# A change to a kernel

A Trainium2 kernel in raw Bass. Each change is traced through the code before it is run; then its result is given, and at the end why.

## The inputs

The reference program's inputs, by name, type and shape:

~~~text
x: float32 [512, 512]
src: int32 [8192]
dst: int32 [8192]
edge_attr_8: float32 [8192, 8]
L0_gnn_Wq: float32 [512, 512]
L0_gnn_bq: float32 [512]
L0_gnn_Wk: float32 [512, 512]
L0_gnn_bk: float32 [512]
L0_gnn_Wv: float32 [512, 512]
L0_gnn_bv: float32 [512]
L0_gnn_Wo: float32 [512, 512]
L0_gnn_bo: float32 [512]
L0_gnn_ln1_g: float32 [512]
L0_gnn_ln1_b: float32 [512]
L0_gnn_ln2_g: float32 [512]
L0_gnn_ln2_b: float32 [512]
L0_gnn_W1: float32 [512, 1024]
L0_gnn_b1: float32 [1024]
L0_gnn_W2: float32 [1024, 512]
L0_gnn_b2: float32 [512]
L1_gnn_W_l: float32 [512, 512]
L1_gnn_b_l: float32 [512]
L1_gnn_W_r: float32 [512, 512]
L1_gnn_gamma: float32 [512]
L1_gnn_beta: float32 [512]
L2_gnn_W1: float32 [512, 1024]
L2_gnn_b1: float32 [1024]
L2_gnn_W2: float32 [1024, 512]
L2_gnn_b2: float32 [512]
L3_gnn_eps: float32 []
L3_gnn_W1: float32 [512, 512]
L3_gnn_b1: float32 [512]
L3_gnn_W2: float32 [512, 512]
L3_gnn_b2: float32 [512]
L3_gnn_gamma: float32 [512]
L3_gnn_beta: float32 [512]
~~~

## The kernel

This version passes the check below. Parts that the changes do not touch are left out, as marked.

~~~python
from collections import namedtuple
from contextlib import ExitStack
import concourse.bass as bass
from concourse import mybir
ALU = mybir.AluOpType
ACT = mybir.ActivationFunctionType
AX = mybir.AxisListType
F32 = mybir.dt.float32
F32R = mybir.dt.float32r
BF16 = mybir.dt.bfloat16
F16 = mybir.dt.float16
I32 = mybir.dt.int32
U16 = mybir.dt.uint16
P = 128
N = 512
D = 512
F = 1024
H = 8
DH = D // H
E = 8192
NT = N // P
FT = F // P
ET = E // P
BW = 14
NBK = -(-N // BW)
KW = H + 1
BROWS = BW * KW
SLOTS = 100
GROUP = 4
NG = SLOTS // GROUP
RING = 2
ACC = 4
# ... lines 33 to 39 left out
HIGHEST = 3e38
UNITS = NT * H // 2
HELD = 8
# ... lines 43 to 51 left out
def gnn_kernel(nc, x, src, dst, bias, eps, cols, rows, wq, wk, wv, wo, w1_0, w2_0,
               wl_t, wr_t, w1_2, w2_2, w1_3t, w2_3t, out):
    ctx = ExitStack()
    with ctx:
        def sb(name, shape, dt=F32):
            return ctx.enter_context(nc.sbuf_tensor(name, shape, dt))
# ... lines 58 to 61 left out
        def sem(name):
            return ctx.enter_context(nc.semaphore(name))
        def k_major(w):
            return w.rearrange("(k p) n -> p k n", p=P)
        ident = sb("ident", [P, P])
        x_sb, x_sb_r = sb_rounded("x_sb", [P, NT, D])
        h_sb, h_sb_r = sb_rounded("h_sb", [P, NT, D])
        z_sb, z_sb_r = sb_rounded("z_sb", [P, NT, D])
# ... lines 70 to 83 left out
        before = sb("before", [P, P])
        loop_i = sb("loop_i", [P, P])
        ones = sb("ones", [P, P])
# ... lines 87 to 95 left out
        rows_u = sb("rows_u", [1, SLOTS], U16)
        rounds_i = sb("rounds_i", [1, 1], I32)
        zero_c = sb("zero_c", [P, 1])
        zero_b = sb("zero_b", [P, 2], BF16)
        top_c = sb("top_c", [H, 1])
        low_col = sb("low_col", [P, NT, H])
        deg = sb("deg", [P, NT])
# ... lines 103 to 108 stand in the diff
        shift = sb("shift", [P, NT])
        bn_mean = sb("bn_mean", [P, NT])
        rsum = sb("rsum", [P, NT, 4])
        dinv_c = sb("dinv_c", [P, NT])
        rcnt_sb = sb("rcnt_sb", [P, N])
        def both(view, full, rounded):
# ... lines 115 to 143 left out
        by_head = big[:, :, :].rearrange("p (t k) n -> p t k n", k=KW)
        counts = by_head[:, :, H, :]
        warm = ident_b[:, :].unsqueeze(1).broadcast_to([P, N // P, P])
        no_edge = t_sb
        q_hi, q_lo, k_lo = x_sb_r, q_t_r, k_t_r
# ... lines 149 to 161 stand in the diff
        wide_at = both(lambda a: a[:, :, :], wide, wide_r)
        wide_lo = both(lambda a: a[:, 1:3, :, :].rearrange("p s t n -> p (s t) n"), wslot, wslot_r)
        c1_hi, c1_lo = both(lambda a: a[:, :, :], q_t, q_t_r), both(lambda a: a[:, :, :], k_t, k_t_r)
        c2_hi = t_lo
        c2_lo = both(lambda a: a[:, 0, :, :], wslot, wslot_r)
# ... lines 167 to 170 left out
        def colp(name, t):
            a, _ = COLS[name]
            return col[:, a + t:a + t + 1]
        def rowp(name):
            return row_bc[:, ROWS.index(name), :]
        acc = ctx.enter_context(nc.psum_tensor("acc", [P, ACC * N], F32))
        bank = [acc[:, i * N:(i + 1) * N] for i in range(ACC)]
        bank += [ctx.enter_context(nc.psum_tensor(f"bank{i}", [P, N], F32)) for i in range(ACC, 8)]
        S = {name: sem(name) for name in (
# ... lines 180 to 186 left out
            "eps_column", "ln_var", "ln_std", "ln_coef", "h_ready", "z_ready",
            "bias_top", "bias_turned", "bias_column", "bias_spread", "bias_low", "lows_mm", "lows_ready", "weights_exp", "turned", "t_ready",
            "meets_ready", "ranks_mm", "ranks_ready", "ends_mm", "ends_ready", "rounds_ready", "slots_ready", "slots_mm",
            "picks_ready", "rows_ready", "picks_mm", "weights_mm", "weights_read", "round_steps", "built", "pair_mm", "pair_steps",
            "evacuated", "staged", "b_out0", "b_out1", "b_out2", "c2_in", "qkv_mm",
# ... lines 192 to 198 stand in the diff
        parts, made = {}, {"hi_scalar": 0, "lo_vector": 0}
        for name, tiles in (("att", NT), ("ff_in", NT), ("ff_mid", FT), ("h1", NT), ("h1_t", NT), ("mean", NT), ("y", NT),
                            ("gcn_in", NT), ("gcn_mid", FT), ("gcn_out", NT), ("h3", NT), ("gin_in", NT),
                            ("gin_mid", NT)):
            hi_by, lo_by = "scalar", "vector"
# ... lines 204 to 211 left out
        def block_parts(n):
            b = NBK - 1 - n
            first, last = b * BW, min((b + 1) * BW, N)
# ... lines 215 to 223 left out
        def _(sp):
            for t in range(NT):
                sp.dma_start(x_sb[:, t, :], x[t * P:(t + 1) * P, :]).then_inc(S[f"x_in{t}"], 16)
# ... lines 227 to 244 left out
            sp.wait_ge(S["st_mm"], UNITS)
            sp.dma_start(c2, counts).then_inc(S["c2_in"], 16)
            for t in range(NT):
                sp.dma_start(x_sb[:, t, :], x[t * P:(t + 1) * P, :]).then_inc(S["x_again"], 16)
            sp.wait_ge(S["c2_in"], 16)
            sp.wait_ge(S["pv_mm"], 2 * NT)
            def load(name, matrix, half=None):
                to = weights[name][0].full
                if half is not None:
                    to = to[:, half * NT:(half + 1) * NT, :]
                elif matrix.shape[1] == F:
                    to = to.rearrange("p (k a) n -> p k (a n)", a=2)
                sp.dma_start(to, k_major(matrix)).then_inc(S[name + "_in"], 16)
            load("w1_0", w1_0)
            load("w2_0", w2_0)
            sp.wait_ge(S["ff1_mm"], FT)
            load("w_lr", wl_t, 0)
            load("w_lr", wr_t, 1)
            sp.wait_ge(S["ff2_mm"], NT)
# ... lines 264 to 274 left out
        def _(pool):
# ... lines 276 to 280 left out
            nc.gpsimd.affine_select(out=ident[:, :], in_=ident[:, :], compare_op=ALU.not_equal, fill=1.0,
                                    base=0, pattern=[[-1, P]], channel_multiplier=1).then_inc(S["consts"], 1)
# ... lines 283 to 291 left out
        def _(act):
# ... lines 293 to 298 left out
            def ln_std(n, t):
                act.wait_ge(S["ln_var"], n * NT + t + 1)
                nc.scalar.activation(std[:, t:t + 1], mv[:, t, 1:2], ACT.Sqrt, bias=eps_c[:, 0:1]
                                     ).then_inc(S["ln_std"], 1)
            def twice(name, t, whole, hi, source, function, done, between=None, **kw):
                nc.scalar.activation(hi.rounded[:, t, :], source, function, **kw).then_inc(S[parts[name][0]], 1)
                if between:
                    between()
                nc.scalar.activation(whole.full[:, t, :], source, function, **kw).then_inc(S[done], 1)
            def ln_relu_parts(n, name, whole, hi, done, ahead=False):
                for t in range(NT):
                    if t == 0 or not ahead:
                        ln_std(n, t)
                    act.wait_ge(S["ln_coef"], n * NT + t + 1)
                    twice(name, t, whole, hi, x_sb[:, t, :], ACT.Relu, done,
                          between=(lambda: ln_std(n, t + 1)) if ahead and t < NT - 1 else None,
                          bias=shift[:, t:t + 1], scale=rstd[:, t:t + 1])
            def ln_relu(n, to, done):
                for t in range(NT):
                    ln_std(n, t)
                    act.wait_ge(S["ln_coef"], n * NT + t + 1)
                    nc.scalar.activation(to[:, t, :], x_sb[:, t, :], ACT.Relu, bias=shift[:, t:t + 1],
                                         scale=rstd[:, t:t + 1]).then_inc(S[done], 1)
            def weight_hi(name, q):
                part = slice(q * FT // 4, (q + 1) * FT // 4)
                lo, hi = weights[name]
                nc.scalar.copy(hi.rounded[:, part, :], lo.full[:, part, :]).then_inc(S[name + "_hi"], 1)
            def to_t(done, banks, to=t_sb, gain=None, offset=None):
                for t in range(NT):
                    act.wait_ge(S["turned"], done + t + 1)
# ... lines 329 to 331 left out
                    nc.scalar.activation(to[:, t, :], bank[banks + t][:, :], ACT.Identity, **kw
                                         ).then_inc(S["t_ready"], 1)
            act.wait_ge(S["eps_column"], 1)
            act.sem_inc(S["evacuated"], ACC)
            def ln_stds(n):
                act.wait_ge(S["ln_var"], n * NT + NT)
                nc.scalar.activation(std[:, :], mv[:, :, 1], ACT.Sqrt, bias=eps_c[:, 0:1]).then_inc(S["ln_std"], NT)
# ... lines 339 to 344 left out
            nc.scalar.activation(std[:, 0:1], eps_c[:, :], ACT.Sqrt).then_inc(S["scalar_order"], 1)
            act.wait_ge(S["scalar_order"], 2)
            ln_stds(0)
            act.wait_ge(S["ln_coef"], NT)
            for t in range(NT):
                nc.scalar.activation(h_sb[:, t, :], x_sb[:, t, :], ACT.Relu, bias=shift[:, t:t + 1],
                                     scale=rstd[:, t:t + 1]).then_inc(S["h_ready"], 1)
# ... lines 352 to 355 left out
            for b in range(NBK):
# ... lines 357 to 367 left out
                else:
                    nc.scalar.copy(a, zero_c[0:BROWS, :].broadcast_to([BROWS, N])).then_inc(S["evacuated"], 1)
            nc.scalar.activation(std[:, 0:1], zero_c[:, :], ACT.Exp).then_inc(S["scalar_order"], 1)
            def counts_out(t):
                act.wait_ge(S["c2_turned"], t + 1)
# ... lines 373 to 376 left out
            for n in range(UNITS):
# ... lines 378 to 380 left out
                for a in range(2):
                    i, h = 2 * n + a, 2 * (n % 4) + a
                    e = held_e[:, i % HELD, :]
                    act.wait_ge(S["lows_found"], i + 1)
                    nc.scalar.activation(e, e, ACT.Exp, bias=low_col[:, n // 4, h:h + 1], scale=-1.0
                                         ).then_inc(S["e_ready"], 1)
            def hi_part(name, t, hi, source, function=ACT.Copy, **kw):
                nc.scalar.activation(hi.rounded[:, t, :], source, function, **kw).then_inc(S[parts[name][0]], 1)
            act.wait_ge(S["wo_in"], 16)
            for t in range(NT):
                nc.scalar.copy(c1_hi.rounded[:, t, :], t_lo.full[:, t, :]).then_inc(S["wo_hi"], 1)
# ... lines 392 to 397 stand in the diff
                    act.wait_ge(S["w1_0_in"], 16)
# ... lines 399 to 414 stand in the diff
                if f < 4:
                    weight_hi("w2_0", f)
            ln_relu_parts(3, "h1", h_at, z_at, "h_ready")
            for t in range(NT):
                act.wait_ge(S["turned"], 3 * NT + t + 1)
                hi_part("h1_t", t, t_at, bank[4 + t][:, :])
# ... lines 421 to 424 left out
            for q in range(4):
                weight_hi("w1_2", q)
            for t in range(NT):
                act.wait_ge(S["bn_var"], t + 1)
                nc.scalar.activation(std[:, t:t + 1], mv[:, t, 1:2], ACT.Sqrt, bias=eps_c[:, 0:1]
                                     ).then_inc(S["bn_std"], 1)
# ... lines 431 to 437 stand in the diff
            for f in range(FT):
                act.wait_ge(S["gcn1_mm"], f + 1)
                twice("gcn_mid", f, wide_lo, wide_at, bank[f][:, :], ACT.Relu, "gcn1_ready", bias=colp("b1_2", f))
            for t in range(NT):
                act.wait_ge(S["gcn2_mm"], t + 1)
                hi_part("gcn_out", t, spare_at, bank[t][:, :], scale=dinv_c[:, t:t + 1])
# ... lines 444 to 453 left out
        def _(dve):
            order = [0]
            def link(ins):
                order[0] += 1
                ins.then_inc(S["vector_order"], 1)
                dve.wait_ge(S["vector_order"], order[0])
            def mark(ins):
                order[0] += 1
                ins.then_inc(S["vector_order"], 1)
            def settle():
                dve.wait_ge(S["vector_order"], order[0])
            def split_lo(name, t, whole, hi, lo=None, ready=None):
                hi_by, before_hi, lo_by, _ = parts[name]
                dve.wait_ge(S[hi_by], before_hi + t + 1)
                if ready:
                    dve.wait_ge(S[ready[0]], ready[1] + t + 1)
                to = whole if lo is None else lo
                nc.vector.tensor_tensor(to.rounded[:, t, :], whole.full[:, t, :], hi.rounded[:, t, :].bitcast(F32),
                                        ALU.subtract).then_inc(S[lo_by], 1)
            def rest_of(name, t, source, hi, lo, scale=None):
                hi_by, before_hi, lo_by, _ = parts[name]
                dve.wait_ge(S[hi_by], before_hi + t + 1)
                if scale is None:
                    ins = nc.vector.tensor_tensor(lo.rounded[:, t, :], source, hi.rounded[:, t, :].bitcast(F32),
                                                  ALU.subtract)
                else:
                    ins = nc.vector.scalar_tensor_tensor(out=lo.rounded[:, t, :], in0=source, scalar=scale,
# ... lines 481 to 483 left out
            def weight_hi(name, q):
                part = slice(q * FT // 4, (q + 1) * FT // 4)
                lo, hi = weights[name]
                nc.vector.tensor_copy(hi.rounded[:, part, :], lo.full[:, part, :]).then_inc(S[name + "_hi"], 1)
            def weight_lo(name, q, after):
                part = slice(q * FT // 4, (q + 1) * FT // 4)
                lo, hi = weights[name]
                dve.wait_ge(S[name + "_hi"], after)
                nc.vector.tensor_tensor(lo.rounded[:, part, :], lo.full[:, part, :], hi.rounded[:, part, :].bitcast(F32),
                                        ALU.subtract).then_inc(S[name + "_lo"], 1)
            def moments(t, source, done):
                link(nc.vector.bn_stats(stats[:, t, :], source[:, t, :]))
                nc.vector.bn_aggr(mv[:, t, :], stats[:, t, :]).then_inc(S[done], 1)
            def ln_coef(n, t, divided=False):
                c = slice(t, t + 1)
                dve.wait_ge(S["ln_std"], n * NT + t + 1)
                link(nc.vector.reciprocal(rstd[:, c], std[:, c]))
                if divided:
                    link(nc.vector.tensor_tensor(rstd[:, c], rstd[:, c], dinv_c[:, c], ALU.mult))
                nc.vector.scalar_tensor_tensor(out=shift[:, c], in0=mv[:, t, 0:1], scalar=-1.0, in1=rstd[:, c],
                                               op0=ALU.mult, op1=ALU.mult).then_inc(S["ln_coef"], 1)
# ... lines 505 to 612 left out
            def qkv_out(n):
                t = n % NT
                dve.wait_ge(S["qkv_mm"], n + 1)
                if n < 2 * NT:
# ... lines 617 to 620 left out
                    ins = nc.vector.scalar_tensor_tensor(out=lo[:, t, :], in0=bank[4 + t][:, :], scalar=b,
                                                         in1=hi[:, t, :].bitcast(F32), op0=ALU.add,
                                                         op1=ALU.subtract)
                else:
                    ins = nc.vector.tensor_tensor(v_sb[:, t, :, 0:DH],
# ... lines 626 to 689 left out
            def edges_out(m):
                source = bank[4][:, :] if m == 0 else c1[:, m, :]
                dve.wait_ge(*((S["c2_turned"], 1) if m == 0 else (S["c1_ready"], 2 if m == 1 else m + 1)))
                nc.vector.tensor_scalar(no_edge[:, m, :], source, 0.0, NO_EDGE, ALU.is_equal, ALU.mult
                                        ).then_inc(S["no_edge_ready"], 1)
            def lowest(n):
# ... lines 696 to 698 left out
                for a in range(2):
# ... lines 700 to 702 left out
                    nc.vector.tensor_tensor_reduce(
                        out=held_e[:, i % HELD, :], in0=bank[2 * (n % 2) + a][:, :], in1=no_edge[:, m, :],
                        scale=-DH ** -0.5, scalar=HIGHEST, op0=ALU.add, op1=ALU.min,
                        accum_out=low_col[:, m, h:h + 1]).then_inc(S["lows_found"], 1)
# ... lines 707 to 714 left out
            def normalise(j):
                m, half = j // 2, j % 2
                dve.wait_ge(S["pv_mm"], j + 1)
                o = bank[6 + half][:, 0:NT * (DH + 1)].rearrange("p (h d) -> p h d", h=NT)
                link(nc.vector.tensor_single_scalar(rsum[:, half, :], o[:, :, DH], TINY, ALU.max))
                link(nc.vector.reciprocal(rsum[:, half, :], rsum[:, half, :]))
                nc.vector.tensor_tensor(z_sb[:, m, half * (D // 2):(half + 1) * (D // 2)].rearrange(
# ... lines 722 to 727 stand in the diff
                if n + 1 < UNITS:
                    lowest(n + 1)
                weigh(n)
                if n < 3:
                    edges_out(n + 1)
                if n >= 2 and n % 2 == 0:
                    normalise(n // 2 - 1)
                if n in (5, 7, 9, 11):
                    t = n // 2 - 2
                    nc.vector.tensor_reduce(deg[:, t:t + 1], counts[:, t, :], AX.X, ALU.add
# ... lines 738 to 764 stand in the diff
                    link(nc.vector.tensor_tensor(h_sb[:, t, :], bank[4 + t][:, :], h_sb[:, t, :], ALU.add))
                    moments(t, h_sb, "ln_var")
# ... lines 767 to 776 stand in the diff
                if f < 2:
                    for t in (2 * f, 2 * f + 1):
                        link(nc.vector.tensor_tensor(h_sb[:, t, :], h_sb[:, t, :], rowp("b2_0"), ALU.add))
                        if t == 0:
                            dve.wait_ge(S["x_again"], 16 * NT)
                        mark(nc.vector.tensor_tensor(h_sb[:, t, :], h_sb[:, t, :], x_sb[:, t, :], ALU.add))
# ... lines 783 to 791 stand in the diff
                nc.vector.tensor_tensor(c1_lo.rounded[:, t, :], c1[:, t, :], c1_hi.rounded[:, t, :].bitcast(F32),
                                        ALU.subtract).then_inc(S["c1_parts_ready"], 1)
            for t in range(NT):
                dve.wait_ge(S["ff2_mm"], t + 1)
                link(nc.vector.tensor_tensor(x_sb[:, t, :], bank[4 + t][:, :], h_sb[:, t, :], ALU.add))
                moments(t, x_sb, "ln_var")
# ... lines 798 to 818 left out
            for t in range(NT):
                d = slice(t * P, (t + 1) * P)
                mark(nc.vector.tensor_copy(c1_hi.rounded[:, t, d], c1[:, t, d]))
            settle()
            for t in range(NT):
                d = slice(t * P, (t + 1) * P)
                nc.vector.tensor_tensor(c1_lo.rounded[:, t, d], c1[:, t, d], c1_hi.rounded[:, t, d].bitcast(F32),
                                        ALU.subtract).then_inc(S["loops_added"], 1)
# ... lines 827 to 833 stand in the diff
                nc.vector.bn_aggr(mv[:, t, :], stats[:, t, :]).then_inc(S["bn_var"], 1)
# ... lines 835 to 857 stand in the diff
                                        ).then_inc(S["agg2_ready"], 1)
            for t in range(NT):
                split_lo("gcn_in", t, t_lo, t_at, ready=("agg2_ready", 0))
            for f in range(FT):
                split_lo("gcn_mid", f, wide_lo, wide_at, ready=("gcn1_ready", 0))
# ... lines 863 to 875 left out
            for t in range(NT):
                nc.vector.tensor_copy(c2_hi.rounded[:, t, :], c2[:, t, :]).then_inc(S["c2_hi_ready"], 1)
            for t in range(NT):
                dve.wait_ge(S["c2_hi_ready"], t + 1)
                nc.vector.tensor_tensor(c2_lo.rounded[:, t, :], c2[:, t, :], c2_hi.rounded[:, t, :].bitcast(F32),
                                        ALU.subtract).then_inc(S["c2_ready"], 1)
# ... lines 882 to 906 left out
            nc.vector.tensor_copy(one_row, ones[0:1, :]).then_inc(S["b2_rows"], 1)
# ... lines 908 to 912 left out
            for t in range(NT):
# ... lines 914 to 916 left out
                nc.vector.bn_aggr(mv[:, t, :], stats[:, t, :]).then_inc(S["ln_var"], 1)
                dve.wait_ge(S["ln_var"], 6 * NT + t + 1)
                mark(nc.vector.scalar_tensor_tensor(out=z_sb[:, t, :], in0=bank[t][:, :], scalar=mv[:, t, 0:1],
                                                    in1=rowp("gamma3"), op0=ALU.subtract, op1=ALU.mult))
                dve.wait_ge(S["ln_std"], 6 * NT + t + 1)
# ... lines 922 to 926 left out
        def _(pe):
            def tile(ap, t):
                return ap[:, t * P:(t + 1) * P]
            def turn(source, first, done):
                for c in range(NT):
# ... lines 932 to 941 stand in the diff
                        if t == NT - 1:
                            last.then_inc(S[done], 1)
            def halves(hi, lo, n=NT):
                return [(hi.rounded[:, k, :], lo.rounded[:, k, :]) for k in range(n)]
            def reads(name, n=NT):
                hi_by, before_hi, lo_by, before_lo = parts[name]
                return [((S[hi_by], before_hi + k + 1), (S[lo_by], before_lo + k + 1)) for k in range(n)]
            def product_by_row(banks, lhs, rhs, ready, done):
                terms = list(zip(lhs, rhs))
                for n, (a, r) in enumerate(terms):
                    pe.wait_ge(*ready[n][0])
# ... lines 953 to 966 stand in the diff
                        pe.wait_ge(*second)
                    for k, (a, r) in enumerate(terms):
                        if ready and m == 0:
# ... lines 970 to 976 stand in the diff
                        highs(m)
                    if m == 0 and weight_lo:
                        pe.wait_ge(S[weight_lo], 4)
                    for k, (a, r) in enumerate(terms):
                        if ready and m == 0:
                            pe.wait_ge(*ready[k][1])
                        nc.tensor.matmul(bank[b][:, :], tile(a[0], m), r[1], start=False, stop=False)
                        last = nc.tensor.matmul(bank[b][:, :], tile(a[1], m), r[0], start=False,
                                                stop=(k == len(terms) - 1))
                    last.then_inc(S[done], 1)
            def keep_warm(b, n):
                for _ in range(n):
                    nc.tensor.matmul(bank[b][:, :].rearrange("p (a n) -> p a n", a=N // P), ident_b[:, :], warm, start=True, stop=True)
            def weight(name, n=FT):
                pe.wait_ge(S[name + "_hi"], 4)
                lo, hi = weights[name]
                if n == NT:
                    lo, hi = (Place(*(v.rearrange("p (k a) n -> p k (a n)", a=2) for v in a)) for a in (lo, hi))
                return halves(hi, lo, n)
            def product(banks, lhs, rhs, done, ready=None, base=0):
                for m, b in enumerate(banks):
                    for k, (a, r) in enumerate(zip(lhs, rhs)):
                        if ready and m == 0:
                            pe.wait_ge(S[ready], base + k + 1)
                        last = nc.tensor.matmul(bank[b][:, :], tile(a, m), r, start=(k == 0),
                                                stop=(k == len(lhs) - 1))
                    last.then_inc(S[done], 1)
            def ks(a, n=NT):
                return [a[:, k, :] for k in range(n)]
            lo, hi = (0, 1, 2, 3), (4, 5, 6, 7)
# ... lines 1007 to 1020 left out
            def bias_turned():
                pe.wait_ge(S["bias_top"], 1)
                nc.tensor.transpose(bank[6][0:H, 0:ET], bmax[0:ET, :], ident[0:ET, 0:ET]).then_inc(S["bias_turned"], 1)
# ... lines 1024 to 1027 left out
            def pair_table(r, c):
                def column(first):
# ... lines 1030 to 1045 left out
                for h in range(H):
                    if type(r) is int:
                        to = bank[6 + h // 4][:, column(h % 4 * SLOTS)]
                    else:
                        to = chunk_w[:, h * GROUP:(h + 1) * GROUP]
                    last = nc.tensor.matmul(to, att_b[:, h, :], pick[:, c], start=True, stop=True)
# ... lines 1052 to 1055 left out
            def qkv_step(n):
                to, left, right, k = qkv[n]
# ... lines 1058 to 1078 left out
            def zeros(banks):
                for b in banks:
                    last = nc.tensor.matmul(bank[b].rearrange("p (a n) -> p a n", n=P),
# ... lines 1082 to 1094 left out
            for g in range(NG - 1):
                pairs(g, g % RING, held[GROUP * (g % 2):GROUP * (g % 2 + 1)])
                if g == 0:
                    pe.wait_ge(S["t_ready"], NT)
# ... lines 1099 to 1115 left out
            def scores(n):
                m, k = n // 4, n % 4
                if n >= 2:
                    pe.wait_ge(S["lows_found"], 2 * n - 2)
                for i, (left, right) in enumerate(((q_hi, k_hi), (q_hi, k_lo), (q_lo, k_hi))):
                    for a in range(2):
                        r = slice(a * DH, (a + 1) * DH)
                        last = nc.tensor.matmul(bank[2 * (n % 2) + a][:, :], left[r, k, m * P:(m + 1) * P],
                                                right[r, k, :], start=(i == 0), stop=(i == 2))
                last.then_inc(S["st_mm"], 1)
            def e_turn(n):
                for a in range(2):
# ... lines 1128 to 1133 left out
                    for t in range(NT):
                        last = nc.tensor.transpose(tile(bank[4 + a], t), tile(held_e[:, i % HELD, :], t), ident[:, :])
                    last.then_inc(S["e_turned"], 1)
            def weighted(n):
                m, half = n // 4, n % 4 // 2
# ... lines 1139 to 1141 left out
                if n >= 4 and n % 2 == 0:
                    pe.wait_ge(S["att_ready"], n // 2 - 1)
                for a in range(2):
                    h = 2 * (n % 4) + a
                    o = bank[6 + half][:, (h % 4) * (DH + 1):(h % 4 + 1) * (DH + 1)]
                    for t in range(NT):
                        last = nc.tensor.matmul(o, by_head[:, t, h, m * P:(m + 1) * P], v_sb[:, t, h, :],
                                                start=(t == 0), stop=(t == NT - 1))
                if n % 2 == 1:
                    last.then_inc(S["pv_mm"], 1)
# ... lines 1152 to 1156 left out
            turn(counts, 4, "c2_turned")
            for n in range(UNITS + 1):
                if n < UNITS:
                    e_turn(n)
                if n + 2 < UNITS:
# ... lines 1162 to 1182 stand in the diff
            pe.wait_ge(S["c1_parts_ready"], NT)
            h1, c1s = halves(z_at, spare_at), halves(c1_hi, c1_lo)
            for k in range(NT):
                pe.wait_ge(*reads("h1")[k][0])
                for i in range(2):
# ... lines 1188 to 1192 left out
            for k in range(NT):
                pe.wait_ge(*reads("h1")[k][1])
                for m in range(NT):
                    last = nc.tensor.matmul(bank[m][:, :], tile(h1[k][1], m), c1s[k][0], start=False,
                                            stop=(k == NT - 1))
                    if k == NT - 1:
                        last.then_inc(S["agg1_mm"], 1)
# ... lines 1200 to 1202 left out
            def lin_part(m, left, right, ready, first, done=None):
                to = bank[4 + m][:, :]
                for k in range(NT):
                    if ready:
                        pe.wait_ge(*ready[k][0])
                    nc.tensor.matmul(to, tile(left[k][0], m), right[k][0], start=(first and k == 0), stop=False)
                for k in range(NT):
                    if ready:
                        pe.wait_ge(*ready[k][1])
                    nc.tensor.matmul(to, tile(left[k][0], m), right[k][1], start=False, stop=False)
                    last = nc.tensor.matmul(to, tile(left[k][1], m), right[k][0], start=False,
                                            stop=(not first and k == NT - 1))
                if done:
                    last.then_inc(S[done], 1)
            def back(t):
                pe.wait_ge(S["bn_ready"], t + 1)
                for c in range(NT):
                    last = nc.tensor.transpose(tile(bank[c], t), tile(bn_t[:, t, :], c), ident[:, :])
                    if t == NT - 1:
                        last.then_inc(S["back_mm"], 1)
            pe.wait_ge(S["w_lr_lo"], 2)
            pe.wait_ge(*reads("h1_t")[NT - 1][1])
            for m in range(NT):
                lin_part(m, w_lr[NT:], h1_t, None, True)
            pe.wait_ge(S["w_lr_lo"], 4)
            for m in range(NT):
                lin_part(m, w_lr[:NT], mean, reads("mean") if m == 0 else None, False, "lin1_mm")
                if m >= 1:
                    back(m - 1)
            back(NT - 1)
            keep_warm(4, 12)
# ... lines 1234 to 1240 stand in the diff
            product_in_parts(hi, halves(c1_hi, c1_lo), halves(spare_at, z_at), reads("gcn_out"), "agg2b_mm")
            pe.wait_ge(S["c2_ready"], NT)
# ... lines 1243 to 1249 stand in the diff
                nc.tensor.matmul(bank[b][:, :], one_row, b2_rows[1], start=False, stop=False)
            product_in_parts(lo, halves(wide_at, wide_lo), w_3[NT:], reads("gin_mid"), "gin2_mm", started=True)
def kernel(**inputs):
    import numpy as np
    import concourse.bacc as bacc
# ... lines 1255 to 1282 left out
~~~

## The check

Each version is built for the chip and then run in the instruction-level simulator with its race detector on. The run must end, and the outputs must be finite and agree with the reference within bounds. A version can fail by a data race, a semaphore race, a deadlock, NaN or inf, wrong values, a read of memory that it has not written, or a refusal by the build. The simulator fills memory that was never written with NaN and refuses most reads of bytes that still belong to an earlier tile.

## Change 1, to the kernel above

~~~diff
--- before.py
+++ after.py
@@ -103,6 +103,8 @@
         eps_c = sb("eps_c", [P, 1])
         gin_c = sb("gin_c", [P, 1])
         stats = sb("stats", [P, NT, 6])
+        stats2 = sb("stats2", [P, NT, 2, 6])
+        rcnt_c = sb("rcnt_c", [P, NT])
         mv = sb("mv", [P, NT, 2])
         std = sb("std", [P, NT])
         rstd = sb("rstd", [P, NT])
@@ -149,13 +151,13 @@
         k_hi = wslot_r[:, 0, :, :]
         held_e = wide
         rcnt_bc, dinv_bc = rcnt_sb[:, :], iota_f[:, :]
-        diag = rcnt_sb[:, :].rearrange("p (t c) -> p t c", t=NT)
         bn_t = wide[:, NT:, :]
         b2_rows = [k_t_r[0:1, 0, :], k_t_r[0:1, 1, :]]
         one_row = k_t_r[0:1, 2, 0:P]
         h_at = both(lambda a: a[:, :, :], h_sb, h_sb_r)
         z_at = both(lambda a: a[:, :, :], z_sb, z_sb_r)
         t_at = both(lambda a: a[:, :, :], t_sb, t_sb_r)
+        FF1_BANKS = (6, 7, 4, 5, 0, 1, 2, 3)
         spare_at = both(lambda a: a[:, :, :, :].rearrange("p t h d -> p (t h d)")[:, 0:NT * D].rearrange(
             "p (t n) -> p t n", t=NT), v_sb, v_sb_r)
         t_lo = both(lambda a: a[:, 3, :, :], wslot, wslot_r)
@@ -192,7 +194,7 @@
             "qkv_ready",
             "c1_ready", "no_edge_ready", "bv_in", "b_ready", "qk_steps", "st_mm", "lows_found", "e_ready", "e_turned",
             "p_ready", "pv_mm", "x_again", "att_ready", "wo_mm", "ff1_mm",
-            "ff1_ready", "ff2_mm", "deg_mm", "deg_diag", "deg_parts", "deg_std", "deg_ready", "loop_steps", "c2_turned", "c2_ready",
+            "ff1_ready", "ff2_mm", "deg_mm", "deg_diag", "deg_parts", "deg_std", "loop_steps", "c2_turned", "c2_ready",
             "agg1_mm", "lin1_mm", "bn_var", "bn_std", "bn_coef", "bn_ready", "back_mm", "y_ready",
             "agg2_mm", "agg2_ready", "gcn1_mm", "gcn1_ready", "gcn2_mm", "gcn2_ready", "agg2b_mm", "agg3_mm",
             "agg3_ready", "gin1_mm", "gin1_ready", "gin2_mm", "b2_rows", "out_ready")}
@@ -392,6 +394,8 @@
             for t in range(NT):
                 act.wait_ge(S["turned"], NT + t + 1)
                 hi_part("att", t, t_at, bank[t][:, :])
+            act.wait_ge(S["deg_parts"], NT)
+            nc.scalar.activation(dinv_c[:, :], deg[:, :], ACT.Sqrt, bias=1.0).then_inc(S["deg_std"], 1)
             for t in range(NT):
                 ln_std(2, t)
                 if t == 0:
@@ -399,16 +403,13 @@
                     weight_hi("w1_0", 0)
                 if t < NT - 1:
                     weight_hi("w1_0", t + 1)
-            nc.scalar.activation(dinv_c[:, :], deg[:, :], ACT.Sqrt, bias=1.0).then_inc(S["deg_std"], 1)
             for t in range(NT):
                 act.wait_ge(S["turned"], 2 * NT + t + 1)
                 hi_part("ff_in", t, t_at, bank[t][:, :], ACT.Identity, bias=colp("ln2_b", t), scale=colp("ln2_g", t))
             to_t(2 * NT, 0, t_lo.full, "ln2_g", "ln2_b")
-            act.wait_ge(S["deg_ready"], 2)
-            nc.scalar.activation(dinv_bc[:, :], dinv_bc[:, :], ACT.Sqrt, bias=1.0).then_inc(S["deg_std"], 1)
             for f in range(FT):
                 act.wait_ge(S["ff1_mm"], f + 1)
-                twice("ff_mid", f, wide_lo, wide_at, bank[(4 + f) % 8][:, :], ACT.Silu, "ff1_ready",
+                twice("ff_mid", f, wide_lo, wide_at, bank[FF1_BANKS[f]][:, :], ACT.Silu, "ff1_ready",
                       bias=colp("b1_0", f))
                 if f == 0:
                     act.wait_ge(S["w2_0_in"], 16)
@@ -431,7 +432,24 @@
                 act.wait_ge(S["bn_coef"], t + 1)
                 nc.scalar.activation(bn_t[:, t, :], bank[4 + t][:, :], ACT.Relu, bias=shift[:, t:t + 1],
                                      scale=rstd[:, t:t + 1]).then_inc(S["bn_ready"], 1)
-            ln_relu_parts(4, "y", z_at, spare_at, "y_ready", ahead=True)
+            def y_hi(t):
+                act.wait_ge(S["ln_coef"], 4 * NT + t + 1)
+                hi_part("y", t, spare_at, x_sb[:, t, :], ACT.Relu, bias=shift[:, t:t + 1], scale=rstd[:, t:t + 1])
+            def y_whole(t):
+                nc.scalar.activation(z_at.full[:, t, :], x_sb[:, t, :], ACT.Relu, bias=shift[:, t:t + 1],
+                                     scale=rstd[:, t:t + 1]).then_inc(S["y_ready"], 1)
+            ln_std(4, 0)
+            y_hi(0)
+            ln_std(4, 1)
+            y_hi(1)
+            ln_std(4, 2)
+            y_whole(0)
+            y_hi(2)
+            ln_std(4, 3)
+            y_whole(1)
+            y_hi(3)
+            y_whole(2)
+            y_whole(3)
             for t in range(NT):
                 act.wait_ge(S["agg2_ready"], t + 1)
                 hi_part("gcn_in", t, t_at, t_lo.full[:, t, :])
@@ -722,6 +740,15 @@
                                             "p (h d) -> p h d", h=NT), o[:, :, 0:DH],
                                         rsum[:, half, :].unsqueeze(2).broadcast_to([P, NT, DH]), ALU.mult
                                         ).then_inc(S["att_ready"], 1)
+            def on_diagonal(to, column):
+                nc.vector.tensor_tensor(to.rearrange("p (t c) -> p t c", t=NT),
+                                        ident[:, :].unsqueeze(1).broadcast_to([P, NT, P]),
+                                        column[:, :].unsqueeze(2).broadcast_to([P, NT, P]), ALU.mult
+                                        ).then_inc(S["deg_diag"], 1)
+            def wo_lo(t):
+                dve.wait_ge(S["wo_hi"], t + 1)
+                nc.vector.tensor_tensor(t_lo.rounded[:, t, :], t_lo.full[:, t, :],
+                                        c1_hi.rounded[:, t, :].bitcast(F32), ALU.subtract).then_inc(S["wo_lo"], 1)
             edges_out(0)
             lowest(0)
             for n in range(UNITS):
@@ -738,27 +765,23 @@
                                             ).then_inc(S["deg_parts"], 1)
                 if n == 13:
                     dve.wait_ge(S["deg_parts"], NT)
-                    nc.vector.tensor_tensor(diag, ident[:, :].unsqueeze(1).broadcast_to([P, NT, P]),
-                                            deg[:, :].unsqueeze(2).broadcast_to([P, NT, P]), ALU.mult
-                                            ).then_inc(S["deg_diag"], 1)
+                    link(nc.vector.tensor_single_scalar(rcnt_c[:, :], deg[:, :], 1.0, ALU.max))
+                    link(nc.vector.reciprocal(rcnt_c[:, :], rcnt_c[:, :]))
+                    on_diagonal(rcnt_bc, rcnt_c)
                 if n == 4:
                     dve.wait_ge(S["rows_in"], 16 * (len(ROWS) - 1))
                 if n in (6, 8, 10, 12):
                     mark(nc.vector.tensor_tensor(h_sb[:, n // 2 - 3, :], h_sb[:, n // 2 - 3, :], rowp("bo"), ALU.add))
+            settle()
+            for t in range(NT - 1):
+                wo_lo(t)
             normalise(UNITS // 2 - 1)
-            dve.wait_ge(S["deg_mm"], 1)
-            nc.vector.tensor_copy(dinv_bc[:, :], bank[0][:, :]).then_inc(S["deg_ready"], 1)
-            settle()
-            for t in range(NT):
-                dve.wait_ge(S["wo_hi"], t + 1)
-                nc.vector.tensor_tensor(t_lo.rounded[:, t, :], t_lo.full[:, t, :],
-                                        c1_hi.rounded[:, t, :].bitcast(F32), ALU.subtract).then_inc(S["wo_lo"], 1)
+            wo_lo(NT - 1)
             for t in range(NT):
                 rest_of("att", t, bank[t][:, :], t_at, c1_lo)
-            dve.wait_ge(S["deg_ready"], 1)
-            nc.vector.tensor_single_scalar(rcnt_bc[:, :], dinv_bc[:, :], 1.0, ALU.max).then_inc(S["deg_ready"], 1)
-            dve.wait_ge(S["deg_ready"], 2)
-            nc.vector.reciprocal(rcnt_bc[:, :], rcnt_bc[:, :]).then_inc(S["rcnt_ready"], 1)
+            dve.wait_ge(S["deg_std"], 1)
+            link(nc.vector.reciprocal(dinv_c[:, :], dinv_c[:, :]))
+            on_diagonal(dinv_bc, dinv_c)
             for t in range(NT + 1):
                 if t < NT:
                     dve.wait_ge(S["wo_mm"], t + 1)
@@ -767,10 +790,14 @@
                 if t >= 1:
                     ln_coef(2, t - 1)
                     ln_plain(2, t - 1, h_sb)
+            dve.wait_ge(S["deg_mm"], 2)
+            nc.vector.tensor_copy(rcnt_bc, bank[4][:, :]).then_inc(S["rcnt_ready"], 1)
+            nc.vector.tensor_copy(dinv_bc, bank[5][:, :]).then_inc(S["dinv_ready"], 1)
+            for q in range(3):
+                weight_lo("w1_0", q, q + 1)
             for t in range(NT):
                 split_lo("ff_in", t, t_lo, t_at, ready=("t_ready", NT))
-            for q in range(4):
-                weight_lo("w1_0", q, q + 1)
+            weight_lo("w1_0", 3, 4)
             for f in range(FT):
                 dve.wait_ge(S["ff1_ready"], f + 1)
                 split_lo("ff_mid", f, wide_lo, wide_at)
@@ -783,9 +810,6 @@
                 elif f < 6:
                     weight_lo("w2_0", f - 2, f - 1)
             settle()
-            dve.wait_ge(S["deg_std"], 2)
-            nc.vector.reciprocal(dinv_bc[:, :], dinv_bc[:, :]).then_inc(S["dinv_ready"], 1)
-            nc.vector.reciprocal(dinv_c[:, :], dinv_c[:, :]).then_inc(S["dinv_ready"], 1)
             dve.wait_ge(S["wo_mm"], NT)
             for t in range(NT):
                 link(nc.vector.tensor_copy(c1_hi.rounded[:, t, :], c1[:, t, :]))
@@ -827,7 +851,7 @@
             for t in range(NT):
                 mark(nc.vector.tensor_tensor(x_sb[:, t, :], x_sb[:, t, :], h_sb[:, t, :], ALU.add))
             settle()
-            for t in range(NT):
+            def bn_coefs(t):
                 c = slice(t, t + 1)
                 dve.wait_ge(S["lin1_mm"], t + 1)
                 link(nc.vector.bn_stats(stats[:, t, :], bank[4 + t][:, :]))
@@ -835,23 +859,52 @@
                 dve.wait_ge(S["bn_var"], t + 1)
                 link(nc.vector.scalar_tensor_tensor(out=bn_mean[:, c], in0=mv[:, t, 0:1], scalar=colp("b_l", t),
                                                     in1=colp("b_l", t), op0=ALU.add, op1=ALU.subtract))
+                link(nc.vector.tensor_single_scalar(bn_mean[:, c], bn_mean[:, c], -1.0, ALU.mult))
                 dve.wait_ge(S["bn_std"], t + 1)
                 link(nc.vector.reciprocal(rstd[:, c], std[:, c]))
                 link(nc.vector.tensor_tensor(rstd[:, c], rstd[:, c], colp("gamma1", t), ALU.mult))
-                link(nc.vector.scalar_tensor_tensor(out=shift[:, c], in0=bn_mean[:, c], scalar=-1.0,
-                                                    in1=rstd[:, c], op0=ALU.mult, op1=ALU.mult))
-                nc.vector.tensor_tensor(shift[:, c], shift[:, c], colp("beta1", t), ALU.add
-                                        ).then_inc(S["bn_coef"], 1)
-                weight_lo("w1_2", t, t + 1)
-            for t in range(NT + 1):
-                if t < NT:
-                    dve.wait_ge(S["back_mm"], t + 1)
-                    link(nc.vector.tensor_tensor(x_sb[:, t, :], bank[t][:, :], x_sb[:, t, :], ALU.add))
-                    moments(t, x_sb, "ln_var")
-                if t >= 1:
-                    ln_coef(4, t - 1, divided=True)
+                nc.vector.scalar_tensor_tensor(out=shift[:, c], in0=rstd[:, c], scalar=bn_mean[:, c],
+                                               in1=colp("beta1", t), op0=ALU.mult, op1=ALU.add
+                                               ).then_inc(S["bn_coef"], 1)
+            def add_column(c):
+                dve.wait_ge(S["back_mm"], c + 1)
+                d = slice(c * P, (c + 1) * P)
+                return nc.vector.tensor_tensor(x_sb[:, :, d],
+                                               acc[:, :].rearrange("p (t n) -> p t n", t=NT)[:, :, d],
+                                               x_sb[:, :, d], ALU.add)
+            def half_stats(t, half):
+                return nc.vector.bn_stats(stats2[:, t, half, :], x_sb[:, t, half * (D // 2):(half + 1) * (D // 2)])
+            def add_half(t):
+                dve.wait_ge(S["back_mm"], NT)
+                d = slice(D // 2, D)
+                return nc.vector.tensor_tensor(x_sb[:, t, d], bank[t][:, d], x_sb[:, t, d], ALU.add)
+            def ln_moments(t):
+                link(half_stats(t, 1))
+                nc.vector.bn_aggr(mv[:, t, :], stats2[:, t, :, :].rearrange("p a s -> p (a s)")
+                                  ).then_inc(S["ln_var"], 1)
+            weight_lo("w1_2", 0, 1)
+            weight_lo("w1_2", 1, 2)
+            bn_coefs(0)
+            weight_lo("w1_2", 2, 3)
+            bn_coefs(1)
+            mark(add_column(0))
+            bn_coefs(2)
+            link(add_column(1))
+            mark(half_stats(0, 0))
+            bn_coefs(3)
+            for t in range(1, NT):
+                mark(half_stats(t, 0))
+            link(add_half(0))
+            for t in range(NT):
+                ln_moments(t)
+                if t < NT - 1:
+                    mark(add_half(t + 1))
+                ln_coef(4, t, divided=True)
+                if t < NT - 1:
+                    settle()
             for t in range(NT):
                 split_lo("y", t, z_at, spare_at, ready=("y_ready", 0))
+            weight_lo("w1_2", 3, 4)
             for t in range(NT):
                 dve.wait_ge(S["agg2_mm"], t + 1)
                 nc.vector.tensor_tensor(t_lo.full[:, t, :], bank[4 + t][:, :], dinv_bc[:, :], ALU.mult
@@ -932,10 +985,10 @@
                     for t in range(NT):
                         last = nc.tensor.transpose(tile(bank[first + c], t), tile(source[:, t, :], c), ident[:, :])
                     last.then_inc(S[done], 1)
-            def turn_by_row(source, first, ready, base, done, warm=None):
+            def turn_by_row(source, first, ready, base, done, between=None):
                 for t in range(NT):
-                    if warm and t == NT // 2:
-                        keep_warm(warm, 7)
+                    if between and t == NT // 2:
+                        between()
                     pe.wait_ge(S[ready], base + t + 1)
                     for c in range(NT):
                         last = nc.tensor.transpose(tile(bank[first + c], t), tile(source[:, t, :], c), ident[:, :])
@@ -953,14 +1006,15 @@
                     for i in range(2):
                         for m, b in enumerate(banks):
                             nc.tensor.matmul(bank[b][:, :], tile(a[0], m), r[i], start=(n == 0 and i == 0), stop=False)
-                for n, (a, r) in enumerate(terms):
-                    pe.wait_ge(*ready[n][1])
-                    for m, b in enumerate(banks):
+                for m, b in enumerate(banks):
+                    for n, (a, r) in enumerate(terms):
+                        if m == 0:
+                            pe.wait_ge(*ready[n][1])
                         last = nc.tensor.matmul(bank[b][:, :], tile(a[1], m), r[0], start=False,
                                                 stop=(n == len(terms) - 1))
-                        if n == len(terms) - 1:
-                            last.then_inc(S[done], 1)
-            def product_in_parts(banks, lhs, rhs, ready, done, group=1, weight_lo=None, second=None, started=False):
+                    last.then_inc(S[done], 1)
+            def product_in_parts(banks, lhs, rhs, ready, done, group=1, weight_lo=None, second=None, started=False,
+                                 by_tile=0, free={}):
                 terms = list(zip(lhs, rhs))
                 def highs(m):
                     if second and m == NT:
@@ -970,7 +1024,13 @@
                             pe.wait_ge(*ready[k][0])
                         nc.tensor.matmul(bank[banks[m]][:, :], tile(a[0], m), r[0], start=(k == 0 and not started),
                                          stop=False)
-                for m in range(group):
+                for k, (a, r) in enumerate(terms if by_tile else ()):
+                    pe.wait_ge(*ready[k][0])
+                    for m in range(by_tile):
+                        if k == 0 and m in free:
+                            pe.wait_ge(*free[m])
+                        nc.tensor.matmul(bank[banks[m]][:, :], tile(a[0], m), r[0], start=(k == 0), stop=False)
+                for m in range(by_tile, group):
                     highs(m)
                 for m, b in enumerate(banks):
                     if m >= group:
@@ -1162,21 +1222,28 @@
                     scores(n + 2)
                 if n >= 1:
                     weighted(n - 1)
-                if n == UNITS - 1:
-                    pe.wait_ge(S["lows_found"], 2 * UNITS)
-                    pe.wait_ge(S["deg_diag"], 1)
-                    nc.tensor.matmul(bank[0][:, :], ones[:, :], diag.rearrange("p t c -> p (t c)"),
-                                     start=True, stop=True).then_inc(S["deg_mm"], 1)
-            pe.wait_ge(S["deg_ready"], 1)
-            pe.wait_ge(S["att_ready"], 2 * NT)
-            turn(z_sb, 0, "turned")
+            pe.wait_ge(S["lows_found"], 2 * UNITS)
+            for t in range(NT):
+                pe.wait_ge(S["att_ready"], 2 * NT - 1 if t == NT - 1 else 2 * t + 2)
+                for c in range(NT):
+                    if t == NT - 1 and c == NT // 2:
+                        pe.wait_ge(S["att_ready"], 2 * NT)
+                    last = nc.tensor.transpose(tile(bank[c], t), tile(z_sb[:, t, :], c), ident[:, :])
+                    if t == NT - 1:
+                        last.then_inc(S["turned"], 1)
             pe.wait_ge(S["wo_in"], 16)
             pe.wait_ge(S["wo_hi"], NT)
             pe.wait_ge(S["wo_lo"], NT)
             product_in_parts(hi, halves(t_at, c1_lo), halves(c1_hi, t_lo), reads("att"), "wo_mm", group=2)
-            turn_by_row(z_sb, 0, "z_ready", NT, "turned", warm=4)
-            product_in_parts(hi + lo, weight("w1_0", NT), halves(t_at, t_lo), reads("ff_in"), "ff1_mm",
-                             group=FT, weight_lo="w1_0_lo", second=(S["t_ready"], 2 * NT))
+            def degree_rows():
+                pe.wait_ge(S["deg_diag"], 2)
+                for b, diagonal in ((4, rcnt_bc), (5, dinv_bc)):
+                    nc.tensor.matmul(bank[b][:, :], ones[:, :], diagonal, start=True, stop=True
+                                     ).then_inc(S["deg_mm"], 1)
+            turn_by_row(z_sb, 0, "z_ready", NT, "turned", between=degree_rows)
+            product_in_parts(FF1_BANKS, weight("w1_0", NT), halves(t_at, t_lo), reads("ff_in"), "ff1_mm",
+                             group=FT, weight_lo="w1_0_lo", second=(S["t_ready"], 2 * NT), by_tile=NT,
+                             free={2: (S["rcnt_ready"], 1), 3: (S["dinv_ready"], 1)})
             pe.wait_ge(S["ff1_ready"], NT)
             product_in_parts(hi, halves(wide_at, wide_lo, FT), weight("w2_0"), reads("ff_mid", FT), "ff2_mm",
                              weight_lo="w2_0_lo")
@@ -1234,7 +1301,7 @@
             pe.wait_ge(S["loops_added"], NT)
             product_by_row(hi, halves(spare_at, z_at), halves(c1_hi, c1_lo), reads("y"), "agg2_mm")
             product_in_parts(lo + hi, weight("w1_2", NT), halves(t_at, t_lo), reads("gcn_in"), "gcn1_mm",
-                             group=NT, weight_lo="w1_2_lo")
+                             group=NT, weight_lo="w1_2_lo", by_tile=NT)
             pe.wait_ge(S["gcn1_ready"], NT)
             product_in_parts(lo, halves(wide_at, wide_lo, FT), weight("w2_2"), reads("gcn_mid", FT), "gcn2_mm",
                              weight_lo="w2_2_lo")
@@ -1243,7 +1310,7 @@
             product_by_row(lo, halves(t_at, h_at), halves(c2_hi, c2_lo), reads("h3"), "agg3_mm")
             w_3 = weight("w_3")
             product_in_parts(hi, w_3[:NT], halves(spare_at, z_at), reads("gin_in"), "gin1_mm",
-                             group=NT, weight_lo="w_3_lo")
+                             group=NT, weight_lo="w_3_lo", by_tile=NT)
             pe.wait_ge(S["b2_rows"], 3)
             for b in lo:
                 nc.tensor.matmul(bank[b][:, :], one_row, b2_rows[0], start=True, stop=False)
~~~

### Trace

1. Hunks in diff order.
   - New SBUF: `stats2` [P,4,2,6] and `rcnt_c` [P,4]. `diag` is dropped, and `FF1_BANKS = (6,7,4,5,0,1,2,3)` is added.
   - `deg_ready` is dropped.
   - ACT: the sqrt of `deg` into `dinv_c` moves before the `ln_std(2, t)` loop, behind `deg_parts`. The sqrt of `dinv_bc` goes. `ff_mid` reads `bank[FF1_BANKS[f]]`. The `y` parts are reordered.
   - DVE: `on_diagonal` and `wo_lo` are added, and the reciprocals are taken on columns. Copies from banks 4 and 5 go to `rcnt_bc` and `dinv_bc`. `w1_0` lows move. `bn_coefs`, `add_column`, `half_stats`, `add_half` and `ln_moments` are added, and the `w1_2` lows move.
   - PE: `between` hook, loop order in `product_by_row`, `by_tile`/`free`, a split z transpose, `degree_rows`, and `by_tile=NT` on three products.

2. Space. `stats2` adds 4·2·6·4 = 192 bytes and `rcnt_c` adds 16 bytes per partition. Growth is small and the total cannot be formed.

3. z transposes at the end of attention. Could a transpose read `z_sb` before `normalise` writes it? `normalise(j)` raises `att_ready` to j+1 and writes tile j//2, half j%2. For t=0 the wait is 2, for t=2 it is 6, and for t=3 it is 7. At c=2, where the second half begins, it becomes 8. Banks 0-3 still held scores; the wait `lows_found` ≥ 2·16 = 32 covers both score banks of the last unit. `turned` still gains 4. The old reader of bank 0 (`deg_ready`) is gone together with the matmul that wrote it. This closes.

4. `wo_lo(0..2)` ahead of `normalise(7)`. It waits for `wo_hi` 1 to 3, which ACT issues after its last Exp. That Exp waits for `lows_found` 32, already issued by DVE, and `weigh(15)` precedes `wo_lo`. `normalise(7)` then waits for `pv_mm` 8 from `weighted(15)`, which depends on no `wo_lo`. The printed lines show no cycle. The SP line that loads `wo` is left out.

5. Degree rows. At n=13 DVE links the max and the reciprocal of `rcnt_c` and puts them on the diagonal, so `deg_diag`=1. After `deg_std` 1 it links the reciprocal of `dinv_c` and gives `deg_diag`=2. PE runs `degree_rows` at t=2 of `turn_by_row`, having waited for `z_ready` NT+2. Are `wo` results in banks 4 and 5 still unread? DVE's adds for t=0 and t=1 are linked before the `z_ready` increment for tile 1, so they are finished. Each output column then sums one nonzero product, giving the column's value on all partitions. DVE waits for `deg_mm` 2 before overwriting both diagonals, so PE has finished reading them.

6. FF1 banks. The first product needs `ff_in` hi, hence the final `turned`, hence `z_ready` 2NT, by which time DVE has read banks 6 and 7. Output m=2 is bank 4 and waits for `rcnt_ready` 1. Output m=3 is bank 5 and waits for `dinv_ready` 1. Output m=4 is bank 0 and waits for `t_ready` 2NT through `second`. ACT reads banks 6, 7, 4, 5 for f=0..3, so `ff1_ready` ≥ 4 still releases exactly banks 4-7 for `w2_0`. This closes.

7. `dinv_ready` formerly ended at 2 and now ends at 1. Any waits on it outside the diff would stand in left-out lines, so no finding rests on it.

8. `by_tile` for `gcn1` and `gin1`: m=0..3 each start at k=0 with `start=True`, and `range(4, 4)` adds no second high pass. In `product_by_row` the lows wait only at m=0, which covers all n before the later banks. Sums are unchanged.

9. BN arithmetic. `bn_mean` is negated under a link, then `shift = rstd * (-mean) + beta1`. This equals the old value. Two 256-element `bn_stats` aggregate to the 512-element moments.

10. BN waits, the new DVE order: `bn_coefs(0)`, `bn_coefs(1)`, `mark(add_column(0))`, `bn_coefs(2)`, `link(add_column(1))`, `bn_coefs(3)`. `add_column(0)` begins with `dve.wait_ge(S["back_mm"], c + 1)`, a wait for 1. Who raises `back_mm` to 1, and when? The unchanged PE code reads `def back(t): pe.wait_ge(S["bn_ready"], t + 1)`, then for each c a transpose into `tile(bank[c], t)`, and `if t == NT - 1: last.then_inc(S["back_mm"], 1)`. By hand:
   - `back(0)`: 4 transposes, `back_mm` stays 0.
   - `back(1)` and `back(2)`: still 0.
   - `back(3)`: c=0 gives 1, c=3 gives 4.

   The old consumer wanted bank t complete in all four columns, which this count means. The new consumer adds feature column c over all four banks, yet still meets the old count.

11. Following the dependency: `back(3)` waits for `bn_ready` 4. ACT raises that for t=3 only after `act.wait_ge(S["bn_coef"], t + 1)`, a wait for 4. DVE has incremented `bn_coef` only in `bn_coefs(0)` and `bn_coefs(1)`, so it stands at 2. The third and fourth increments lie behind `add_column(0)` in DVE program order. ACT stops at t=2 waiting for `bn_coef` 3; PE stops in `back(2)` waiting for `bn_ready` 3; DVE waits for `back_mm` 1. Could another increment open it? The old loop needed `back_mm` t+1 to certify finished bank t, and the PE increment is the only printed source. The circle closes: DVE → PE → ACT → DVE.

12. Remaining places. ACT's `y` sequence waits for `ln_var` and `ln_coef` in order; DVE's `ln_moments(t)` and `ln_coef(4, t)` alternate compatibly with it. `shift` and `rstd` would be rewritten only after `back_mm` 4, hence after ACT's `bn_t` reads. No separate fault appears.

13. Weighing. The cycle in step 11 holds on every schedule, since each engine's waits are in its own program order. The earlier hunks close on printed lines. The forecast is a stall at the first `add_column`, before any output is written.

Verdict before the run: it deadlocks (chance of passing: 4 in 100).

### Result

The version deadlocked.

~~~text
DeadlockException: Deadlock detected!
simulate(): machine quiescent with 57 timeline(s) still parked — deadlock:
  core 0 I-178: parked on SemWait { wait: SyncWait { sync_type: semaphore, id: 224, ant_name: Some("gcn1_mm"), wait_mode: sem_ge_imm, wait_value: Some(8), wait_reg: None }, receive_overhead_ns: 0 }
  core 0 I-1793: parked on SemWait { wait: SyncWait { sync_type: semaphore, id: 220, ant_name: Some("back_mm"), wait_mode: sem_ge_imm, wait_value: Some(1), wait_reg: None }, receive_overhead_ns: 7 }
  core 0 I-4620: parked on SemWait { wait: SyncWait { sync_type: semaphore, id: 219, ant_name: Some("bn_ready"), wait_mode: sem_ge_imm, wait_value: Some(3), wait_reg: None }, receive_overhead_ns: 29 }
[cut]
~~~

## Trying a fix

Steps 10 and 11 found it: I-1793 waits for `back_mm` 1 in `add_column(0)`, I-4620 for `bn_ready` 3 in `back(2)`. The message is cut before ACT. One `back_mm` increment per completed feature column supplies what `add_column` asks and still totals 4.

~~~diff
--- before.py
+++ after.py
@@ -1286,6 +1286,5 @@
                 for c in range(NT):
                     last = nc.tensor.transpose(tile(bank[c], t), tile(bn_t[:, t, :], c), ident[:, :])
-                    if t == NT - 1:
-                        last.then_inc(S["back_mm"], 1)
+                last.then_inc(S["back_mm"], 1)
             pe.wait_ge(S["w_lr_lo"], 2)
             pe.wait_ge(*reads("h1_t")[NT - 1][1])
~~~

`back(0)` needs only `bn_ready` 1 and `back(1)` only 2, so the waits of `add_column(0)` and `add_column(1)` can be met; `add_half` still waits for all four. The new risk is that DVE reads one column of banks 0-3 while PE may write the next: disjoint bytes but shared banks, should the check object to that. Left-out waits on `back_mm` and `dinv_ready`, if there are any, could also stall; the final `back_mm` total is unchanged. Chance of passing: 83 in 100.

The patched version failed with a data race.

~~~text
PsumBankConflict: PSUM bank conflict (core 0): PE WRITE(acc) and the earlier DVE READ(acc) both use PSUM bank 0, partitions 0-31, and nothing orders them: the earlier instruction is DVE instruction #506 and engine PE is only synchronized with DVE instructions through #505. Two engines may not access one 2048-byte PSUM bank within the same 32-partition quadrant at the same time, reads included and whether or not their bytes overlap (here partitions 0-127 on DVE and 0-127 on PE): the bank is one single-ported RAM per partition and the hardware does not arbitrate. On trn2 the NEFF runs to completion and NRT reports TRAINIUM_NC_ERROR_TYPE_PSUM_COLLISION (NRT_EXEC_COMPLETED_WITH_ERR, code 1004), a colliding read can return corrupted data and a colliding Activation or DVE write is mostly dropped; measured for every pairing of a PE write, an Activation read or write and a DVE read or write in one block, clean across quadrants and across banks. Order the two with a semaphore wait, or put them on different banks. (neuron-cc's scheduler fences such pairs, in a pass concourse does not run; Tile
~~~

### A second try, on top of the first

The deadlock is gone; the first patch was right but fell short, exposing a fault that the stall had hidden. `add_column` reads one feature column from all four of banks 0-3. After `back(0)` it needs only `back_mm` 1, while `back(1)` needs only `bn_ready` 2, which comes from `bn_coefs(1)`, ahead of `add_column(0)`. The message names DVE #506 as the reader, very likely `add_column(0)`, with PE synchronized only through #505. The bytes differ, but the bank is shared. `add_column(1)` stands likewise beside `back(2)`. PE must learn that each column read has finished. `bn_coef` t + 2 comes from `bn_coefs(t + 1)`, whose links settle `add_column(t - 1)`, so `back(1)` needs 3 and `back(2)` needs 4. The message's end is cut.

~~~diff
--- before.py
+++ after.py
@@ -1284,4 +1284,6 @@
             def back(t):
                 pe.wait_ge(S["bn_ready"], t + 1)
+                if 1 <= t < NT - 1:
+                    pe.wait_ge(S["bn_coef"], t + 2)
                 for c in range(NT):
                     last = nc.tensor.transpose(tile(bank[c], t), tile(bn_t[:, t, :], c), ident[:, :])
~~~

`back(1)` follows `lin_part(2)`, which gives the `lin1_mm` 3 that `bn_coefs(2)` needs; `back(2)` follows `lin_part(3)` in the same way, so no circle forms. `back(3)` comes after `bn_coef` 4, and `add_half` waits for `back_mm` 4, so every read of banks 0-3 is fenced. No semaphore or byte is added. What remains is a fault in code the run had not reached, or in a left-out `dinv_ready` wait, if there is one. Chance of passing: 84 in 100.

The patched version passed the check.

The run confirms that the count and the fence together satisfy the check; the patched version was not run on a chip. The stall had not hidden the reported conflict: with the count of change 1 every `back_mm` increment came from `back(3)`, after `back(1)` and `back(2)`, so it was the first patch that let `add_column(0)` run beside `back(1)`. The patch adds more order than needed: `back(1)` and `back(2)` wait for the whole of `bn_coefs(2)` and `bn_coefs(3)`, although only `add_column(0)` and `add_column(1)` had to finish. That gives up the overlap of `back(1)` with `bn_coefs(2)` and of `back(2)` with `bn_coefs(3)`.

## Why change 1 failed

The deciding rule comes from the code: a wait needs an increment that does not itself depend on it. In the passing kernel the `back_mm` waits came after the whole coefficient loop, so nothing that fed `back(3)` stood behind them.

The second fault has its own rule: two engines may not access one PSUM bank in the same quadrant at once, even at disjoint bytes. The Trainium skill's PSUM page states it. The old waits protected the banks as well: increment t + 1 came with the last transpose into bank t, in `back(3)`, and the consumer then read bank t alone, so no `back` still wrote to a bank that VectorE was reading. Counting by column takes that protection away.

A chip would hang on the first fault too (not run); the Trainium skill's page on debugging hangs lists unsatisfiable semaphore waits as a cause.

The trace in hindsight. Steps 10 and 11 decided the first fault. Step 11 has one false clause: "ACT stops at t=2 waiting for `bn_coef` 3". The loop first executes `act.wait_ge(S["bn_var"], t + 1)`, and `bn_var` stands at 2 because `bn_coefs(2)` has not run, so the stop is at `bn_var` 3. The circle is unchanged.

Step 10 saw that the new consumer adds a feature column "over all four banks", but step 12 concluded "No separate fault appears" without asking which transposes write to those banks meanwhile. In change 1 itself the first increment comes from the c = 0 transpose of `back(3)`, which does not cover its transposes into banks 1 to 3; the deadlock keeps the read of `add_column(0)` from being reached. The run of the first try showed the same kind of conflict in bank 0, very likely with `back(1)`. Steps 4 and 7 met left-out lines and said so. The patched version keeps the changes of steps 3 to 8, which settles them for the check.

To carry over. When a consumer's wait is moved ahead of work that feeds its producer, count at which trip the producer first brings that semaphore to the awaited value, and check that this trip needs nothing behind the moved wait. Where the count is then made finer, check that the producer's next trip is ordered after the consumer's read wherever the two, on different engines, touch one PSUM bank in the same quadrant.
